# A change to a kernel

A Trainium2 kernel in Tile. Each change is traced through the code before it is run; then its result is given, and at the end why.

## The reference

~~~python
import numpy as np
import jax
import jax.numpy as jnp
def _softmax(x, axis=-1):
    return jax.nn.softmax(x, axis=axis)
def _gelu(x):
    return jax.nn.gelu(x, approximate=True)
def _silu(x):
    return jax.nn.silu(x)
def _sigmoid(x):
    return jax.nn.sigmoid(x)
def _layernorm(x, axis=-1, eps=1e-5):
    m = jnp.mean(x, axis=axis, keepdims=True)
    v = jnp.var(x, axis=axis, keepdims=True)
    return (x - m) / jnp.sqrt(v + eps)
def _scatter_add(tgt, idx, src, axis=0):
    return tgt.at[idx].add(src)
def _segment_sum(src, seg, n):
    return jax.ops.segment_sum(src, seg, n)
kernel_name = 'mk_adj_preln_d1_adj_256_ff77d3'
def setup_inputs(seed: int = 0):
    np.random.seed(seed)
    _w = jnp.asarray
    def _rec_inputs():
        import jax
        import jax.numpy as jnp
        _gk = jax.random.key(seed)
        x = 7.22e-05 + 1 * jax.random.normal(jax.random.fold_in(_gk, 1), (64, 256, 256), jnp.float32)
        _a = jax.random.bernoulli(jax.random.fold_in(_gk, 2), 0.0625, (64, 256, 256))
        _a = jnp.logical_or(_a, jnp.swapaxes(_a, -1, -2))
        _a = jnp.logical_or(_a, jnp.eye(256, dtype=bool))
        _af = _a.astype(jnp.float32)
        adj = _af
        return x, adj
    x, adj = _rec_inputs()
    def _L0_gnn_setup():
        import jax, jax.numpy as jnp
        import numpy as np
        from jax import lax
        DIM = 256
        EPS = 1e-05
        def _bn(h, g, b, m, v):
            scale = g / jnp.sqrt(v + EPS)
            return h * scale[None, :, None] + (b - m * scale)[None, :, None]
        def _conv1d(h, w, pad):
            return lax.conv_general_dilated(h, w, window_strides=(1,), padding=[(pad, pad)], dimension_numbers=('NCH', 'OIH', 'NCH'))
        key = jax.random.key(seed)
        ks = jax.random.split(key, 16)
        bs, n, d = (16, 2048, DIM)
        s = 0.05
        return {'x': jax.random.normal(ks[0], (bs, n, d), jnp.float32), 'mask': jnp.ones((bs, n, n), jnp.float32), 'w_se': jax.random.normal(ks[1], (3, d), jnp.float32) * s, 'b_se': jnp.zeros((3,), jnp.float32), 'conv1_w': jax.random.normal(ks[2], (d, d, 1), jnp.float32) * s, 'bn1_g': jnp.ones((d,), jnp.float32), 'bn1_b': jnp.zeros((d,), jnp.float32), 'bn1_m': jnp.zeros((d,), jnp.float32), 'bn1_v': jnp.ones((d,), jnp.float32), 'conv2_w': jax.random.normal(ks[3], (d, d, 17), jnp.float32) * s, 'bn2_g': jnp.ones((d,), jnp.float32), 'bn2_b': jnp.zeros((d,), jnp.float32), 'bn2_m': jnp.zeros((d,), jnp.float32), 'bn2_v': jnp.ones((d,), jnp.float32), 'w_msg': jax.random.normal(ks[4], (d, d), jnp.float32) * s, 'b_msg': jnp.zeros((d,), jnp.float32), 'w_ih': jax.random.normal(ks[5], (3 * d, 2 * d), jnp.float32) * s, 'b_ih': jnp.zeros((3 * d,), jnp.float32), 'w_hh': jax.random.normal(ks[6], (3 * d, d), jnp.float32) * s, 'b_hh': jnp.zeros((3 * d,), jnp.float32)}
    _L0_gnn_all = _L0_gnn_setup()
    _L0_gnn_in = {k: v for k, v in _L0_gnn_all.items() if k in ('w_se', 'b_se', 'conv1_w', 'bn1_g', 'bn1_b', 'bn1_m', 'bn1_v', 'conv2_w', 'bn2_g', 'bn2_b', 'bn2_m', 'bn2_v', 'w_msg', 'b_msg', 'w_ih', 'b_ih', 'w_hh', 'b_hh', )}
    del _L0_gnn_all
    return {
        "x": x,
        "adj": adj,
        "L0_gnn_w_se": _L0_gnn_in["w_se"],
        "L0_gnn_b_se": _L0_gnn_in["b_se"],
        "L0_gnn_conv1_w": _L0_gnn_in["conv1_w"],
        "L0_gnn_bn1_g": _L0_gnn_in["bn1_g"],
        "L0_gnn_bn1_b": _L0_gnn_in["bn1_b"],
        "L0_gnn_bn1_m": _L0_gnn_in["bn1_m"],
        "L0_gnn_bn1_v": _L0_gnn_in["bn1_v"],
        "L0_gnn_conv2_w": _L0_gnn_in["conv2_w"],
        "L0_gnn_bn2_g": _L0_gnn_in["bn2_g"],
        "L0_gnn_bn2_b": _L0_gnn_in["bn2_b"],
        "L0_gnn_bn2_m": _L0_gnn_in["bn2_m"],
        "L0_gnn_bn2_v": _L0_gnn_in["bn2_v"],
        "L0_gnn_w_msg": _L0_gnn_in["w_msg"],
        "L0_gnn_b_msg": _L0_gnn_in["b_msg"],
        "L0_gnn_w_ih": _L0_gnn_in["w_ih"],
        "L0_gnn_b_ih": _L0_gnn_in["b_ih"],
        "L0_gnn_w_hh": _L0_gnn_in["w_hh"],
        "L0_gnn_b_hh": _L0_gnn_in["b_hh"],
    }
def reference(x, adj, L0_gnn_w_se, L0_gnn_b_se, L0_gnn_conv1_w, L0_gnn_bn1_g, L0_gnn_bn1_b, L0_gnn_bn1_m, L0_gnn_bn1_v, L0_gnn_conv2_w, L0_gnn_bn2_g, L0_gnn_bn2_b, L0_gnn_bn2_m, L0_gnn_bn2_v, L0_gnn_w_msg, L0_gnn_b_msg, L0_gnn_w_ih, L0_gnn_b_ih, L0_gnn_w_hh, L0_gnn_b_hh):
    import jax
    import jax.numpy as jnp
    def _L0_gnn_ref(x, mask, w_se, b_se, conv1_w, bn1_g, bn1_b, bn1_m, bn1_v, conv2_w, bn2_g, bn2_b, bn2_m, bn2_v, w_msg, b_msg, w_ih, b_ih, w_hh, b_hh):
        import jax, jax.numpy as jnp
        import numpy as np
        from jax import lax
        DIM = 256
        EPS = 1e-05
        def _bn(h, g, b, m, v):
            scale = g / jnp.sqrt(v + EPS)
            return h * scale[None, :, None] + (b - m * scale)[None, :, None]
        def _conv1d(h, w, pad):
            return lax.conv_general_dilated(h, w, window_strides=(1,), padding=[(pad, pad)], dimension_numbers=('NCH', 'OIH', 'NCH'))
        d = x.shape[-1]
        xc = jnp.transpose(x, (0, 2, 1))
        h = _bn(_conv1d(xc, conv1_w, 0), bn1_g, bn1_b, bn1_m, bn1_v)
        h = jax.nn.relu(h)
        h = _bn(_conv1d(h, conv2_w, 8), bn2_g, bn2_b, bn2_m, bn2_v)
        x_conv = jnp.transpose(jax.nn.relu(h + xc), (0, 2, 1))
        s = x @ w_se.T + b_se
        sq = jnp.sum(s * s, axis=-1)
        dist = sq[:, :, None] + sq[:, None, :] - 2.0 * jnp.einsum('bnd,bmd->bnm', s, s)
        A = jnp.exp(-dist) * mask
        msg = jax.nn.relu(x @ w_msg.T + b_msg)
        x_nmp = jnp.einsum('bnm,bmd->bnd', A, msg)
        x_in = jnp.concatenate([x_conv, x_nmp], axis=-1)
        gi = x_in @ w_ih.T + b_ih
        gh = x @ w_hh.T + b_hh
        gi_r, gi_z, gi_n = (gi[..., :d], gi[..., d:2 * d], gi[..., 2 * d:])
        gh_r, gh_z, gh_n = (gh[..., :d], gh[..., d:2 * d], gh[..., 2 * d:])
        r = jax.nn.sigmoid(gi_r + gh_r)
        z = jax.nn.sigmoid(gi_z + gh_z)
        nn_ = jnp.tanh(gi_n + r * gh_n)
        return (1.0 - z) * nn_ + z * x
    h = jnp.maximum(_layernorm(x, axis=-1), 0.0)
    x = x + _L0_gnn_ref(h, adj, L0_gnn_w_se, L0_gnn_b_se, L0_gnn_conv1_w, L0_gnn_bn1_g, L0_gnn_bn1_b, L0_gnn_bn1_m, L0_gnn_bn1_v, L0_gnn_conv2_w, L0_gnn_bn2_g, L0_gnn_bn2_b, L0_gnn_bn2_m, L0_gnn_bn2_v, L0_gnn_w_msg, L0_gnn_b_msg, L0_gnn_w_ih, L0_gnn_b_ih, L0_gnn_w_hh, L0_gnn_b_hh)
    return x
~~~

## The kernel

This version passes the check below. Parts that the changes do not touch are left out, as marked.

~~~python
from collections import deque
from contextlib import ExitStack
import cmath
import math
import numpy as np
import concourse.bass as bass
import concourse.tile as tile
from concourse import mybir
from concourse.masks import make_identity
from concourse._compat import with_exitstack
FP = mybir.dt.float32
U16 = mybir.dt.uint16
AF = mybir.ActivationFunctionType
ALU = mybir.AluOpType
LN_EPS = 1e-5
BN_EPS = 1e-5
R2 = math.sqrt(0.5)
C8, T8 = math.cos(math.pi / 8), math.tan(math.pi / 8)
C16, T16 = math.cos(math.pi / 16), math.tan(math.pi / 16)
C5, T5 = math.cos(5 * math.pi / 16), math.tan(5 * math.pi / 16)
class Slots:
    def __init__(self, t, A, n, E):
        self.t = t.rearrange("p (a c n e) -> p a c n e", a=A, c=2, n=n)
    def among(self, a, b):
        s = Slots.__new__(Slots)
        s.t = self.t[:, a:b]
        return s
    def __call__(self, c, s, n=1, step=1):
        if c is None:
            v = self.t.rearrange("p a c n e -> p (a c) n e")
        else:
            v = self.t[:, :, c]
        return v[:, :, s:s + step * (n - 1) + 1:step, :]
class Fft:
    def __init__(self, vector, scalar):
        self.v, self.a = vector, scalar
    def stt(self, out, x, s, y):
        self.v.scalar_tensor_tensor(out, x, s, y, op0=ALU.mult, op1=ALU.add)
    def add(self, out, x, y):
        self.v.tensor_add(out, x, y)
    def sub(self, out, x, y):
        self.v.tensor_sub(out, x, y)
    def scale(self, x, s):
        self.a.mul(x, x, s)
# ... lines 45 to 105 left out
    def branch_back(self, Y, T, h):
        t = T5 if h else T16
        b = h // 2
        d = (lambda c, s, n=1: T(c, s, n))
        q = [self.sub(d(0, 0, 2), Y(0, h, 2), Y(1, h, 2)),
             self.sub(d(0, 2, 2), Y(0, h + 4, 2), Y(1, h + 4, 2)),
             self.add(Y(0, h, 2), Y(0, h, 2), Y(1, h, 2)),
             self.add(Y(0, h + 4, 2), Y(0, h + 4, 2), Y(1, h + 4, 2)),
             self.stt(Y(1, h, 2), d(0, 2, 2), t, d(0, 0, 2)),
             self.stt(Y(1, h + 4, 2), d(0, 0, 2), -t, d(0, 2, 2))]
        q += [self.sub(T(0, 0, 2), Y(0, h, 2, 4), Y(0, h + 1, 2, 4)),
              self.sub(T(1, 0), Y(1, h), Y(1, h + 5)),
              self.add(T(1, 1), Y(1, h + 4), Y(1, h + 1)),
              self.add(Y(0, h, 2, 4), Y(0, h, 2, 4), Y(0, h + 1, 2, 4)),
              self.add(Y(1, h), Y(1, h), Y(1, h + 5)),
              self.sub(Y(1, h + 4), Y(1, h + 4), Y(1, h + 1)),
              self.stt(Y(None, h + 1), T(None, 1), T8, T(None, 0)),
              self.stt(Y(None, h + 5), T(None, 0), -T8, T(None, 1))]
        return q
    def odd_back(self, Y, T):
        q = []
        for c, ro in ((0, 1.0), (1, C5 / C16)):
            q += [self.stt(T(c, 0), Y(c, 2), -ro, Y(c, 0)),
                  self.stt(T(c, 2), Y(c, 6), -ro, Y(c, 4)),
                  self.stt(T(c, 1), Y(c, 7), -ro, Y(c, 1)),
                  self.stt(T(c, 3), Y(c, 3), ro, Y(c, 5)),
                  self.stt(Y(c, 0), Y(c, 2), ro, Y(c, 0)),
                  self.stt(Y(c, 4), Y(c, 6), ro, Y(c, 4)),
                  self.stt(Y(c, 1), Y(c, 7), ro, Y(c, 1)),
                  self.stt(Y(c, 5), Y(c, 3), -ro, Y(c, 5))]
        q += [self.add(Y(None, 2, 2), T(None, 0, 2), T(None, 2, 2)),
              self.sub(Y(None, 6, 2), T(None, 2, 2), T(None, 0, 2))]
        return q
    def odd_factors(self, Y):
        return [self.scale(Y(c, s, 2, 4), f) for c, s, f in (
            (0, 1, C8), (1, 0, C16), (1, 1, C16 * C8), (0, 2, R2), (0, 3, R2 * C8), (1, 2, R2 * C16),
            (1, 3, R2 * C16 * C8))]
# ... lines 143 to 156 left out
    def q_factors(self, Y):
        return [self.scale(Y(c, s, 2, 2), f) for c, s, f in ((0, 1, R2), (1, 0, C8), (1, 1, R2 * C8))]
    def p_back(self, Y, T):
        return [self.sub(T(0, 0), Y(1, 4), Y(0, 4)),
# ... lines 161 to 171 left out
                self.sub(Y(0, 6, 2), T(0, 0, 2), Y(0, 6, 2))]
    def join(self, Yu, Yv, T, part):
        yu, yv, t = (lambda s, v=v: v(None, s, 4).rearrange("p (o g) n e -> p o g (n e)", o=2)[:, :, part]
                     for v in (Yu, Yv, T))
        return [self.add(t(0), yu(4), yu(0)),
                self.sub(yu(4), yu(4), yu(0)),
                self.sub(yv(0), t(0), yv(0)),
                self.sub(yv(4), yu(4), yv(4))]
WIDTH = {FP: 4, U16: 2}
class Task:
    __slots__ = ("engine", "call", "cost", "size", "preds", "succs", "late", "first", "begin", "done", "what")
    def __init__(self, engine, call, cost, size, first):
        self.engine, self.call, self.cost, self.size, self.first = engine, call, cost, size, first
        self.preds, self.succs, self.late = set(), [], math.inf
        import sys as _s
        f=_s._getframe(3)
        self.what='/'.join(str(x) for x in (f.f_code.co_name,f.f_lineno,f.f_back.f_code.co_name,f.f_back.f_lineno,f.f_locals.get('i',f.f_back.f_locals.get('i'))))
class Proxy:
    def __init__(self, rec, name):
        self.rec, self.name = rec, name
    def __getattr__(self, op):
        return lambda *args, **kw: self.rec.record(self.name, op, args, kw)
class Recorder:
    LANES = 8
    TURN = 1.9
    CALM = 20.0
    LAG = {"tensor": 0.25, "vector": 0.14, "scalar": 0.16, "gpsimd": 0.2, "sync": 0.0}
    OWN = {"tensor": 0.0, "vector": 0.12, "scalar": 0.12, "gpsimd": 0.1, "sync": 0.0}
    def __init__(self, nc):
        self.nc, self.tasks, self.live, self.masks = nc, [], {}, {}
        self.first, self.planned, self.dma = None, 0, 2.3
        self.lanes = [deque([0.0] * self.LANES) for _ in range(2)]
        self.free = dict.fromkeys(self.LAG, 0.0)
        self.last, self.behind = {}, None
        for name in ("tensor", "vector", "scalar", "gpsimd", "sync"):
            setattr(self, name, Proxy(self, name))
# ... lines 208 to 236 left out
    def run(self, ap):
        n = WIDTH[ap.dtype]
        for step, count in reversed(list(ap.ap)):
            if step * WIDTH[ap.dtype] != n and count > 1:
                break
            n *= count
        return n
    def share(self, *aps):
        dims = [next((n for _, n in ap.ap if n > 1), 1) for ap in aps]
        return max(k for k in range(1, 17) if all(n % k == 0 for n in dims))
    def access(self, k, ap, write):
# ... lines 248 to 259 left out
        self.live[ap.tensor.name] = keep
    def record(self, engine, op, args, kw):
        method = getattr(getattr(self.nc, engine), op)
        out = kw["out"] if "out" in kw else args[0]
# ... lines 264 to 267 left out
        size = 0
# ... lines 269 to 298 left out
        self.last[engine] = k
# ... lines 300 to 307 left out
    def lag(self, u, v):
        return 0.0 if u.size else (self.OWN if u.engine == v.engine else self.LAG)[u.engine]
    def cost(self, t):
        return 3.2 + t.size if t.size else t.cost
    def plan(self, fixed=False):
        T, new = self.tasks, range(self.planned, len(self.tasks))
        self.planned = len(T)
# ... lines 315 to 330 left out
        def enable(k):
            at = max((T[p].done + self.lag(T[p], T[k]) for p in T[k].preds), default=0.0)
            ready[T[k].engine].append((at, k))
# ... lines 334 to 338 left out
        self.pace = 0.0
        def when(e, at, t):
            now = max(free[e], at)
            if t.size:
                now = max(now, self.lanes[e == "gpsimd"][0])
                if e != "gpsimd" and self.pace + self.CALM < t.late < math.inf:
                    now = max(now, self.dma - 1.0)
            return now
        def commit(k, e, at, now):
            t = T[k]
            ready[e].remove((at, k))
# ... lines 350 to 371 left out
        while len(order) < len(new):
            best = []
            for e in ready:
                cand = [(when(e, at, T[k]), T[k].late, k, at) for at, k in ready[e]]
                if cand:
                    now = min(cand)[0]
                    best.append((now, min(c[1:] for c in cand if c[0] <= now + 1e-9), e))
            now, (_, k, at), e = min(best)
            commit(k, e, at, now)
        return order
    def emit(self, fixed=False):
        for k in self.plan(fixed):
            self.tasks[k].call()
ROOTS = [cmath.exp(1j * math.pi * (f + 8 * h + 16 * c) / 16) for f in (1, 5) for c in (0, 1) for h in (0, 1)]
ROOTS += [cmath.exp(1j * math.pi * (f + 8 * c) / 8) for c in (0, 1) for f in (1, 5)]
ROOTS += [cmath.exp(1j * math.pi * (1 + 4 * c) / 4) for c in (0, 1)] + [1j]
def filter_points(bins, taps):
    cols = []
    for n in bins:
        z = [(ROOTS[n] if n < 15 else 1.0) ** (taps - 1 - t) for t in range(taps)]
        if n < 15:
            cols += [[v.real for v in z], [v.imag - v.real for v in z], [-v.real - v.imag for v in z]]
        else:
            cols += [[1.0] * taps, [(-1.0) ** (taps - 1 - t) for t in range(taps)]]
    return np.array(cols, np.float64).T
@with_exitstack
def kernel_body(
    ctx: ExitStack,
    tc: tile.TileContext,
    x: bass.AP,
    adj: bass.AP,
    se_wT: bass.AP,
    se_b: bass.AP,
# ... lines 405 to 415 left out
):
    nc = Recorder(tc.nc)
    P = 128
    B, N, D = x.shape
    G = 2
    GB = 8
    PB = GB // G
    NB = B // GB
    NP = B // G
    DC = D // P
    MC = N // P
    W = G * N
    TAPS = c2_wT.shape[1]
    SE = se_wT.shape[1]
    KD = 3 * SE
    Q = 32
    L = 16
    NW = N // L
    BINS = 16
    assert DC == 2 and MC == 2 and W == 512 and B % GB == 0 and KD <= Q
    assert TAPS == L + 1 and NW == 16
    const = ctx.enter_context(tc.tile_pool(name="const", bufs=1))
    psum = ctx.enter_context(tc.tile_pool(name="psum", bufs=1, space=bass.MemoryType.PSUM))
    dram = ctx.enter_context(tc.tile_pool(name="dram", bufs=1, space=bass.MemoryType.DRAM))
# ... lines 440 to 442 left out
        def __init__(self, tiles):
            self.tiles, self.n = list(tiles), -1
        def __call__(self):
            self.n += 1
            return self.tiles[self.n % len(self.tiles)]
    def keep(name, *dims):
        return const.tile([P, *dims], FP, name=name)
    SL = GB * DC * L * NW
# ... lines 451 to 459 left out
    w_c1 = keep("w_c1", DC, D)
    w_msg = keep("w_msg", DC, D + SE)
    b_msg = keep("b_msg", D + SE)
    Z = keep("z", 2, G * MC, Q)
    ZT = keep("zT", (1 + MC) * P)
    h1 = keep("h1", G * DC, L, NW + 2)
    x_rows, adj_rows = keep("x", G * MC, D), keep("adj", G * MC, N)
    e_tile, msg_tile = keep("e", G, MC, N), keep("msg", G, MC, D + SE)
    hts = Ring(keep(f"hT{k}", DC, W) for k in range(6))
    st, mv, rstd, shift = (Ring(keep(f"{name}{k}", *dims) for k in range(2)) for name, dims in (
        ("st", (G * MC, 6)), ("mv", (G * MC, 2)), ("rstd", (G * MC,)), ("shift", (G * MC,))))
    SLOTS = 9
    WARM = 35
    slots = [keep(f"wb{k}", DC, D) for k in range(SLOTS)]
    aux = Ring(psum.tile([P, W], FP, name=f"aux{k}") for k in range(4))
    acc = Ring(psum.tile([P, 2, W], FP, name=f"acc{k}") for k in range(2))
    Yvt = keep("Yv", SL)
    Yv = Slots(Yvt, GB * DC, L // 2, NW)
    stage_ctx = ExitStack()
    stage = stage_ctx.enter_context(tc.tile_pool(name="stage", bufs=1))
    adjh = keep("adjh", 2 * MC * W // 2).bitcast(U16).rearrange("p (k w) -> p k w", w=W)
    IN = ("h", "xc", "xn")
    U, V = (Slots(t, GB * DC, L // 2, NW) for t in (Ut, Vt))
    PT, Sv, T = (Slots(t, GB * DC, L // 4, NW) for t in (PTt, Svt, Tt))
    Yu = V
    def rows(t, g):
        return t[g].rearrange("(b h c) d -> h b (c d)", h=L // 2, c=MC)
    def row_tile(t, g):
        return t[:, g * MC:(g + 1) * MC, :].rearrange("p c d -> p (c d)")
    def graph(t, g):
        return t[:, g * N:(g + 1) * N]
    def chunk(t, g, c):
        return t[:, g * N + c * P:g * N + (c + 1) * P]
    SPARE = {k + 1: t[:, SL // 4:] for k, t in enumerate((Tt, Svt, PTt))}
    X, ADJ, HT, XNM, STATS = {}, {}, {}, {}, {}
    def load_rows(t, src, i, eng, rows=rows):
        for g in range(G):
            eng.dma_start(out=row_tile(t, g), in_=rows(src, G * i + g))
    def blocks(t, g):
        return t[g].rearrange("(b h c) d -> b h (c d)", h=L // 2, c=MC)
    def load_x(i, eng=nc.sync):
        if i >= NP:
            return
        X[i] = SPARE[i].rearrange("p (q d) -> p q d", d=D) if i in SPARE else x_rows
        load_rows(X[i], x, i, eng, blocks if i <= PB else rows)
    BY_DMA = 4
    ADJD = {}
    def turn_adj(i):
        if i >= NP:
            return
        nc.sync.dma_start_transpose(out=halves, in_=adj[G * i:G * (i + 1)].rearrange("g n m -> (g n) m").bitcast(U16))
        ADJD[i] = halves_d()
        nc.sync.dma_start(out=ADJD[i].rearrange("k p n -> p k n"), in_=halves)
    def load_adj(i, eng=nc.gpsimd):
        if i >= NP:
            return
        if i < BY_DMA:
            load_rows(adj_rows, adj, i, eng)
            return
        for q in range(2 * MC):
            v = ADJD[i].rearrange("k (a h q) n -> q h (k a) n", a=2 * MC, h=L // 2)
            nc.sync.dma_start(out=adjh[:, q], in_=v[q])
    def join_adj(i):
        if not BY_DMA <= i < NP:
            return
        v = adj_rows.bitcast(U16).rearrange("p (g c) (n j) -> p j c g n", g=G, j=2)
        u = adjh.rearrange("p (c j) (g n) -> p j c g n", j=2, g=G)
        for j in range(2):
            nc.scalar.copy(v[:, j], u[:, j])
    halves_d = Ring(dram.tile([2 * MC, P, W], U16, name=f"halves_d{k}") for k in range(6))
    KG = P // TAPS
    NG = -(-P // KG)
    FULL = NG - 1
    MAIN = KG * TAPS // 16 * 16
    PARTS = [(0, FULL // 6), (FULL // 6, FULL // 3), (FULL // 3, FULL)]
    PASSES = [range(0, 6), range(6, 12), range(12, 16)]
    LAST = P - FULL * KG
    taps = stage.tile([KG * TAPS, NG, DC, D], FP, name="taps")
    evicted = Ring(Yvt[:, k * W:(k + 1) * W] for k in range(8))
    bank_points = [filter_points(p, TAPS) for p in PASSES]
    bank_points.append(filter_points(range(BINS), TAPS))
    points = [stage.tile([P, (KG if n < len(PASSES) else LAST) * f.shape[1]], FP, name=f"points{n}")
              for n, f in enumerate(bank_points)]
    def load_taps(dc, a, b, eng):
        v = c2_wT[dc * P + a * KG:dc * P + b * KG].rearrange("(g k) t o -> (k t) g o", k=KG)
        eng.dma_start(out=taps[:MAIN, a:b, dc, :], in_=v[:MAIN])
    def load_last_taps(dc, eng):
        v = c2_wT[dc * P:dc * P + FULL * KG].rearrange("(g k) t o -> (k t) g o", k=KG)
        eng.dma_start(out=taps[MAIN:KG * TAPS, :FULL, dc, :], in_=v[MAIN:])
    def load_last_group(dc, eng):
        last = c2_wT[dc * P + FULL * KG:(dc + 1) * P]
        eng.dma_start(out=taps[:last.shape[0] * TAPS, FULL, dc, :], in_=last.rearrange("k t o -> (k t) o"))
    def load_points(n, eng):
        f = bank_points[n]
        m = np.zeros((P, KG if n < len(PASSES) else LAST, f.shape[1]), np.float32)
        for k in range(m.shape[1]):
            m[k * TAPS:(k + 1) * TAPS, k] = f
        eng.dma_start(out=points[n], in_=tc.nc.inline_tensor(m.reshape(P, -1), name=f"points{n}").ap())
    ROWS = {}
    def load_vectors(name, srcs, eng):
        n = [v.shape[0] // P for v in srcs]
        t = const.tile([sum(n), P], FP, name=f"{name}_rows")
        for j, v in enumerate(srcs):
            a = sum(n[:j])
            eng.dma_start(out=t[a:a + n[j]], in_=v.rearrange("(k p) -> k p", p=P))
        ROWS[name] = t, n
    nc.first = 0
    nc.gpsimd.memset(e_tile[:, 0], 0.0)
    load_vectors("bn1", bn1, nc.gpsimd)
    load_vectors("bn2", bn2 + [ih_b, hh_b], nc.gpsimd)
    nc.scalar.dma_start(out=w_c1, in_=c1_wT.rearrange("(k p) o -> p k o", p=P))
    load_points(0, nc.scalar)
    for j in range(PB):
        load_x(j)
    for dc in range(DC):
        load_taps(dc, *PARTS[0], nc.sync)
        load_last_taps(dc, nc.sync)
    for n in range(1, len(PASSES) + 1):
        load_points(n, nc.sync)
    for part in PARTS[1:]:
        for dc in range(DC):
            load_taps(dc, *part, nc.sync)
    for dc in range(DC):
        load_last_group(dc, nc.sync)
    nc.first = None
    nc.gpsimd.memset(Z, 0.0)
    nc.gpsimd.memset(Z[:, 0, :, 2 * SE:KD], 1.0)
    nc.gpsimd.memset(Z[:, 1:, :, SE:2 * SE], 1.0)
    nc.gpsimd.memset(h1, 0.0)
    nc.scalar.activation(keep("unused", 1), neg_half[:, :1], AF.Relu)
    mm, transpose = nc.tensor.matmul, (lambda p, v: nc.tensor.transpose(p, v, ident))
    p = aux()
    for _ in range(WARM):
        mm(p[:, :P], e_tile[:, 0, 0, :P], e_tile[:, 0, 0, :P], start=True, stop=True)
    def columns(name):
        t, n = ROWS[name]
        k = sum(n)
        p = aux()
        nc.tensor.transpose(p[:, :k], t, ident[:k, :k])
        c = keep(f"{name}_columns", k)
        nc.vector.tensor_copy(c, p[:, :k])
        return [c[:, sum(n[:j]):sum(n[:j + 1])] for j in range(len(n))]
# ... lines 602 to 608 left out
        nc.behind = None
# ... lines 610 to 618 left out
    BEHIND = {}
    def norm(i):
        stats(i)
        _, m, r, h = STATS[i]
        if i < PB:
            nc.vector.scalar_tensor_tensor(h, m[:, :, 0], -1.0, r, op0=ALU.mult, op1=ALU.mult)
        for j in range(G * MC):
            v = X[i][:, j, :]
            if i == PB or (i == 0 and j < MC):
                nc.vector.tensor_scalar(v, v, m[:, j, 0:1], r[:, j:j + 1], ALU.subtract, ALU.mult)
            else:
                nc.scalar.activation(v, v, AF.Identity, scale=r[:, j:j + 1], bias=h[:, j:j + 1])
        if i == 0:
            BEHIND[1, MC] = nc.last["vector"]
    def fold_bn(params, name, factor=1.0):
        g, b, m, v = params
        scale, shift = keep(f"{name}_scale", DC), keep(f"{name}_shift", DC)
        nc.vector.tensor_scalar(scale, v, BN_EPS, None, ALU.add)
        nc.gpsimd.tensor_tensor(scale, scale, neg_half[:, :DC], ALU.pow)
        nc.vector.tensor_mul(scale, scale, g)
        nc.vector.tensor_mul(shift, m, scale)
        nc.vector.tensor_sub(shift, b, shift)
        if factor != 1.0:
            nc.vector.tensor_scalar(scale, scale, factor, None, ALU.mult)
        return scale, shift
    def transpose_h(i):
        HT[i] = hts()
        for dc in range(DC):
            p = aux()
            for j in range(G * MC):
                transpose(chunk(p, j // MC, j % MC), X[i][:, j, dc * P:(dc + 1) * P])
            t = HT[i][:, dc, :].rearrange("p (q h b) -> p q h b", h=L // 2, b=NW)
            u = p.rearrange("p (q b h) -> p q h b", h=L // 2, b=NW)
            if i == 0 and dc == 0:
                nc.vector.tensor_scalar(t, u, 0.0, None, ALU.max)
            else:
                nc.scalar.activation(t, u, AF.Relu)
    HP = P // 2
    def turn_h(i):
        if i >= NP:
            return
        h = hh.bitcast(FP).rearrange("p k (q d) -> p k q d", d=HP)
        for q in range(G * MC):
            nc.scalar.activation(h[:, :, q], X[i][:, q, :].rearrange("p (k d) -> p k d", d=HP), AF.Relu,
                                 scale=STATS[i][2][:, q:q + 1], bias=STATS[i][3][:, q:q + 1])
        nc.sync.dma_start_transpose(out=halves.rearrange("p k (q n) -> p (k q) n", n=P),
                                    in_=hh.bitcast(FP).rearrange("p k d -> p (k d)").bitcast(U16))
        load_x(i + 1)
    def sort_h(i):
        if i >= NP:
            return
        for j in range(2):
            for k in range(2):
                nc.sync.dma_start(out=hh[k * HP:(k + 1) * HP, j::2, :], in_=halves[j::2, k::2, :])
    def join_h(i):
        if i >= NP:
            return
        HT[i] = hts()
        v = HT[i].bitcast(U16).rearrange("p c (n j) -> p j c n", j=2)
        u = hh.rearrange("p (c j) n -> p j c n", j=2)
        for j in range(2):
            nc.scalar.copy(v[:, j], u[:, j])
    def conv1(i, both=None):
        if i >= NP:
            return
        p = acc() if both else None
        qs = [p[:, o] if both else aux() for o in range(DC)]
        for o, q in enumerate(qs):
            for k in range(DC):
                mm(q, w_c1[:, k, o * P:(o + 1) * P], HT[i][:, k, :], start=(k == 0), stop=(k == DC - 1))
        for o, q in enumerate(qs):
            v = h1.rearrange("p (g o) s b -> p o g s b", o=DC)[:, o, :, :, 1:1 + NW]
            u = q.rearrange("p (g s b) -> p g s b", g=G, b=NW)
            if i == 0 and o == 0:
                nc.vector.tensor_scalar(v, u, s1[:, o:o + 1], h1_shift[:, o:o + 1], ALU.mult, ALU.add)
                nc.vector.tensor_scalar(v, v, 0.0, None, ALU.max)
            else:
                nc.scalar.activation(v, u, AF.Relu, bias=h1_shift[:, o:o + 1], scale=s1[:, o:o + 1])
    def split(i):
        if i >= NP:
            return
        j = i % PB
        hv = h1.rearrange("p a (c h) b -> p (a c) h b", c=2)
        A = slice(2 * G * j * DC, 2 * G * (j + 1) * DC)
        for s, b in ((4, 0), (0, 1)):
            a, bb = hv[:, :, s:s + 4, b:b + NW], hv[:, :, s:s + 4, b + 1:b + 1 + NW]
            fft.sub(V(None, s, 4)[:, A], a, bb)
            fft.add(U(None, s, 4)[:, A], a, bb)
    def forward(k, kinds=(0, 1)):
        a = GB * DC // 2
        u, v, pt, sv, t = (s.among(k * a, (k + 1) * a) for s in (U, V, PT, Sv, T))
        if 0 in kinds:
            fft.odd(v, t, sv)
        if 1 in kinds:
            fft.even(u, pt, t)
    filt = [dram.tile([P, bank_points[n].shape[1], DC, D], FP, name=f"filt{n}") for n in range(len(PASSES))]
    def filters(p, m, g, eng):
        kinds = bank_points[m].shape[1]
        size = min(KG, P - g * KG)
        for dc in range(DC):
            mm(p[:size * kinds, dc * D:(dc + 1) * D], points[m][:size * TAPS, :size * kinds],
               taps[:size * TAPS, g, dc, :], start=dc == 0, stop=True, skip_group_check=True)
        t = taps[:, g].rearrange("p c o -> p (c o)") if m == len(PASSES) - 1 else evicted()
        nc.scalar.copy(t[:size * kinds], p[:size * kinds])
        if m < len(PASSES):
            eng.dma_start(
                out=filt[m][g * KG:g * KG + size].rearrange("k t c o -> (k t) (c o)"), in_=t[:size * kinds])
            return
        for k in range(size):
            for n, f in enumerate(filt):
                a = k * kinds + 3 * PASSES[n][0]
                nc.sync.dma_start(out=f[g * KG + k].rearrange("t c o -> t (c o)"), in_=t[a:a + f.shape[1]])
    free = deque(range(SLOTS))
    WB = deque()
    TURNS = []
    for m in range(0, BINS // 2, 2):
        TURNS += [(n, 0) for n in range(2 * m, 2 * m + 4)]
        for n in range(2 * m, 2 * m + 4, 2):
            TURNS += [(k, kind) for kind in (1, 2) for k in (n, n + 1) if (k, kind) != (BINS - 1, 2)]
    pending = deque()
    def load_kinds(count=SLOTS):
        for _ in range(count):
            if not (free and pending):
                return
            n, kind = pending.popleft()
            WB.append((free.popleft(), n, kind))
            m = n // len(PASSES[0])
            nc.sync.dma_start(out=slots[WB[-1][0]], in_=filt[m][:, 3 * (n - PASSES[m][0]) + kind])
    def operands(n):
        if n < 8:
            c, h = n // 2 % 2, n // 4 * 2 + n % 2
            return Sv(c, h), V(c, 4 + h), V(c, h)
        if n < 12:
            c, h = (n - 8) // 2, n % 2
            return U(c, 4 + h), U(c, h), U(c, 2 + h)
        if n < 14:
            return U(n - 12, 6), PT(n - 12, 2), PT(n - 12, 3)
        if n == 14:
            return U(0, 7), PT(0, 1), PT(1, 1)
        return U(1, 7), PT(1, 0), None
    OPEN = {}
    def product(p, n, kind, start):
        k, a, b = WB.popleft()
        assert (a, b) == (n, kind)
        for o in range(DC):
            for c in range(DC):
                mm(p[:, (n % 2 * DC + o) * P:(n % 2 * DC + o + 1) * P], slots[k][:, c, o * P:(o + 1) * P],
                   operands(n)[kind][:, c::DC, 0, :], start=start and not (o or c), stop=c == DC - 1,
                   skip_group_check=True)
        free.append(k)
        load_kinds(2)
    def begin(m):
        p = OPEN[m] = acc()
        for n in (2 * m, 2 * m + 1):
            product(p[:, 0], n, 0, n % 2 == 0)
        nc.scalar.copy(p[:, 1], p[:, 0])
    def complete(m):
        p = OPEN.pop(m)
        for kind in (1, 2):
            for n in (2 * m, 2 * m + 1):
                if operands(n)[kind] is not None:
                    product(p[:, 2 - kind], n, kind, False)
        re, im = (p[:, c].rearrange("p (n a e) -> p a n e", n=2, e=NW) for c in range(2))
        if m < 4:
            nc.scalar.copy(Yv(m % 2, m // 2 * 2, 2), re)
            nc.scalar.copy(Yv(m % 2, 4 + m // 2 * 2, 2), im)
        elif m < 6:
            nc.scalar.copy(Yu(m - 4, 0, 2), re)
            nc.scalar.copy(Yu(m - 4, 2, 2), im)
        elif m == 6:
            t = Yu.t[:, :, :, 6:8, :].rearrange("p a c n e -> p n a c e")
            nc.scalar.copy(t[:, 0], re)
            nc.scalar.copy(t[:, 1], im)
        else:
            nc.scalar.copy(Yu(0, 5)[:, :, 0], re[:, :, 0])
            nc.scalar.copy(Yu(1, 5)[:, :, 0], im[:, :, 0])
            nc.scalar.copy(Yu(1, 4)[:, :, 0], re[:, :, 1])
            nc.scalar.mul(Yu(0, 4)[:, :, 0], im[:, :, 1], 0.5)
    def xcv(j, o):
        return Yvt[:, (o * GB + G * j) * N:(o * GB + G * (j + 1)) * N]
    def join(i):
        j = i % PB
        fft.join(Yu, Yv, T, slice(2 * G * j, 2 * G * (j + 1)))
        for o in range(DC):
            v = xcv(j, o)
            nc.vector.scalar_tensor_tensor(v, v, s2[:, o:o + 1], HT[i][:, o, :], op0=ALU.mult, op1=ALU.add)
            nc.scalar.activation(v, v, AF.Relu, bias=h2_shift[:, o:o + 1])
# ... lines 806 to 822 left out
    def embed(i):
        if i >= NP:
            return
        p = aux()
        for j in range(2):
            transpose(p[:, j * P:(j + 1) * P], Z[:, j].rearrange("p q s -> p (q s)"))
        nc.scalar.copy(ZT[:, :P], p[:, :P])
        for q in range(G * MC):
            for c in range(MC):
                m = q // MC * MC + c
                nc.scalar.copy(ZT[q * Q:(q + 1) * Q, (1 + c) * P:(2 + c) * P], p[m * Q:(m + 1) * Q, P:2 * P])
    def affinity(i):
        if i >= NP:
            return
        for g in range(G):
            for c in range(MC):
                q = g * MC + c
                p = aux()
                rows_q = slice(q * Q, q * Q + KD)
                mm(p[:, :N], ZT[rows_q, :P], ZT[rows_q, P:], start=True, stop=True)
                nc.scalar.activation(e_tile[:, g, c], p[:, :N], AF.Exp, scale=-1.0)
        for g in range(G):
            for c in range(MC):
                e = e_tile[:, g, c].rearrange("p (c h b) -> p c h b", c=MC, b=NW)
                nc.vector.tensor_mul(e, e, adj_rows[:, g * MC + c].rearrange("p (b h c) -> p c h b", c=MC, b=NW))
        if i < BY_DMA:
            at = adjh.bitcast(FP).rearrange("p a n -> p (a n)").rearrange("p (g c n) -> p g c n", g=G, c=MC)
            for g in range(G):
                q = aux()
                for c in range(MC):
                    for r in range(MC):
                        transpose(q[:, c * N + r * P:c * N + (r + 1) * P], e_tile[:, g, r, c * P:(c + 1) * P])
                nc.scalar.copy(at[:, g].rearrange("p c n -> p (c n)"), q)
        if i + 1 < BY_DMA:
            load_adj(i + 1)
    def aggregate(i):
        if i >= NP:
            return
        XNM[i] = xnms()
        at = e_tile
        if i < BY_DMA:
            at = adjh.bitcast(FP).rearrange("p a n -> p (a n)").rearrange("p (g c n) -> p g c n", g=G, c=MC)
        for dc in range(DC):
            p = aux()
            for g in range(G):
                for c in range(MC):
                    mm(graph(p, g), msg_tile[:, g, c, dc * P:(dc + 1) * P], at[:, g, c, :],
                       start=(c == 0), stop=(c == MC - 1))
            nc.scalar.activation(XNM[i][:, dc, :], p, AF.Copy)
    SUM, ROLE = {}, {}
    def block(i, name, c, g):
        if name == "h":
            return HT[i][:, c, g * N:(g + 1) * N]
        if name == "xn":
            return XNM[i][:, c, g * N:(g + 1) * N]
        o = (c * GB + G * (i % PB) + g) * N
        return Yvt[:, o:o + N]
    def roles():
        if len(free) == SLOTS:
            ROLE.clear()
            for r in ("ah", "axn", "axc", "bh", "bxn", "bxc", "e", "tz0", "tz1"):
                ROLE[r] = free.popleft()
    def give(*names):
        for r in names:
            free.append(ROLE.pop(r))
    def two(t):
        return t.rearrange("p c d -> p (c d)").rearrange("p (j n) -> p j n", n=N)
    def corners(i, name):
        if name == "xc":
            v = Yvt.rearrange("p (q n) -> p q n", n=N)
            q = G * (i % PB)
            return v[:, q:q + GB + 2:GB + 1], v[:, q + 1:q + 2]
        v = (HT if name == "h" else XNM)[i].rearrange("p c (g n) -> p (c g) n", n=N)
        return v[:, 0:4:3], v[:, 1:2]
    def sums(i, name):
        t = SUM[i, name] = [two(slots[ROLE[r + name]]) for r in "ab"]
        v, w = corners(i, name)
        nc.vector.tensor_add(t[0], v, w.to_broadcast([P, 2, N]))
        for k, u in ((0, block(i, name, 1, 1)), (1, block(i, name, 1, 0))):
            nc.vector.tensor_add(t[1][:, k], t[0][:, 0] if k == 0 else t[1][:, 0], u)
    def weight(gate, name, c, m):
        w, k = (w_hh, c) if name == "h" else (w_ih, (DC if name == "xn" else 0) + c)
        return w[:, k, gate * D + m * P:gate * D + (m + 1) * P]
    def extra(gate, name, n):
        return w_x[:, n, IN.index(name), gate]
# ... lines 908 to 922 left out
    RZ = ((0, 0, ("h", "xn", "xc")), (1, 1, ("h", "xn", "xc")))
    NH = ((0, 2, ("xn", "xc")), (1, 2, ("h",)))
    def part(p, k, i, unit, start=False):
        terms = [(half, gate, name) for name in ("h", "xn", "xc") for half, gate, names in unit if name in names]
        for n, (half, gate, name) in enumerate(terms):
            w, v = factors(k, i, gate, name)
            mm(p[:, half * N:(half + 1) * N], w, v, start=start and n == 0, stop=n >= len(terms) - 2,
               skip_group_check=True)
    def weight_sums():
        for names, v in ((slice(0, 1), w_hh.rearrange("p (s c) f -> p s c f", c=DC)),
                         (slice(1, 3), w_ih.rearrange("p (s c) f -> p s c f", c=DC))):
            def at(c, m):
                return v[:, :, c].rearrange("p s (y f) -> p s y f", y=3)[:, :, :, m * P:(m + 1) * P]
            x = [w_x[:, n, names] for n in range(3)]
            fft.sub(x[0], at(0, 1), at(1, 1))
            fft.sub(x[1], at(0, 1), at(0, 0))
            fft.sub(at(0, 1), at(0, 0), x[0])
            fft.add(x[2], at(1, 0), x[1])
            fft.sub(x[2], x[2], at(1, 1))
            nc.vector.tensor_scalar(at(1, 1), at(1, 1), -1.0, None, ALU.mult)
    def seven(i, unit, opened):
        A = acc()
        part(A[:, 0], 1, i, unit, True)
        E = acc()
# ... lines 947 to 960 left out
    def halfs(p, k):
        return p[:, :, k * N:(k + 1) * N]
    def pieces(t):
        return t.rearrange("p (g n) -> p g n", n=N)
    def gates(i, between=None):
        tr, gn = tr_tile, gn_tile
        tz = [slots[ROLE[f"tz{dc}"]].rearrange("p c d -> p (c d)") for dc in range(DC)]
        def rz(dc, p):
            for gate, t in ((0, tr[:, dc]), (1, tz[dc])):
                nc.scalar.activation(pieces(t), halfs(p, gate), AF.Tanh,
                                     bias=b_rz[:, gate * DC + dc:gate * DC + dc + 1], scale=0.5 - dc)
        def n(dc, p):
# ... lines 973 to 984 left out
            for j in range(2):
                nc.scalar.copy(back.bitcast(U16).rearrange("p (c j n) -> p c j n", c=DC, j=2)[:, dc, j], u[:, j])
        def last(dc, g, p):
            a = slice(g * N, (g + 1) * N)
            v, d = gn[:, dc, a], tr[:, dc, a]
# ... lines 990 to 1037 left out
    def deliver(i):
        y = back.rearrange("p (q d) -> p q d", d=D)
        t = gn_tile.rearrange("p c n -> p (c n)").bitcast(U16)
        v = y.bitcast(U16).rearrange("p q (c d j) -> p j c q d", c=DC, j=2)
        u = t.rearrange("p (c j q d) -> p j c q d", j=2, c=DC, d=P)
        for j in range(2):
            nc.scalar.copy(v[:, j], u[:, j])
        for g in range(G):
            nc.gpsimd.dma_start(out=row_tile(y, g), in_=rows(x, G * i + g), accum_op=ALU.add)
            nc.gpsimd.dma_start(out=rows(out, G * i + g), in_=row_tile(y, g))
    FIRST = PARTS[1][1]
    steps = deque((m, g) for g in range(FIRST) for m in range(len(PASSES)))
    steps.extend((0, g) for g in range(FIRST, FULL))
    steps.append((len(PASSES), FULL))
    steps.extend((m, g) for m in range(1, len(PASSES)) for g in range(FIRST, FULL))
    banks = [0]
    def filter_steps(n, wide=True):
        for _ in range(n):
            banks[0] += 1
            p = acc()[:, 0] if wide and banks[0] % 3 == 0 else aux()
            filters(p, *steps.popleft(), nc.gpsimd if len(steps) % 2 else nc.sync)
    norm(0)
    bn1 = columns("bn1")
    s1, h1_shift = fold_bn(bn1, "bn1")
    for j in range(PB):
        if j > 0:
            norm(j)
        transpose_h(j)
        conv1(j, True)
        split(j)
        filter_steps((1, 2, 3, 3)[j])
    *bn2, b_ih, b_hh = columns("bn2")
    s2, h2_shift = fold_bn(bn2, "bn2", 1.0 / L)
    b_rz = keep("b_rz", 2 * DC)
    nc.vector.tensor_add(b_rz, b_ih[:, :2 * DC], b_hh[:, :2 * DC])
    nc.vector.tensor_scalar(b_rz, b_rz, 0.5, None, ALU.mult)
    nc.gpsimd.dma_start(out=w_msg[:, :, D:], in_=se_wT.rearrange("(k p) s -> p k s", p=P))
    for t, v in ((b_msg[:, :D], msg_b), (b_msg[:, D:], se_b)):
        nc.gpsimd.dma_start(out=t, in_=bass.AP(tensor=v.tensor, offset=v.offset, ap=[[0, P], [1, v.shape[0]]]))
    nc.sync.dma_start(out=w_msg[:, :, :D], in_=msg_wT.rearrange("(k p) o -> p k o", p=P))
    load_adj(0, nc.sync)
    load_x(PB)
    for kind in (0, 1):
        for k in range(2):
            forward(k, (kind,))
    THIRD = FULL - FIRST
    filter_steps(len(steps) - THIRD - 8)
    pending.extend(TURNS)
    load_kinds()
    message(0)
    filter_steps(8)
    for b in range(NB):
        i = b * PB
        nxt = i + PB
        if b > 0:
            finish(i - 1)
        begin(0)
        begin(1)
        complete(0)
        embed(i)
        complete(1)
        fft.branch_back(Yv, T, 0)
        if b == 0:
            filter_steps(THIRD // 3, False)
        begin(2)
        affinity(i)
        if b > 0:
            load_adj(i + 1)
            give("tz0", "tz1")
        begin(3)
        if b == 0:
            filter_steps(THIRD // 3, False)
        complete(2)
        complete(3)
        if b == 0:
            filter_steps(len(steps), False)
            norm(nxt)
        fft.branch_back(Yv, T, 2)
        fft.odd_back(Yv, T)
        if b == 0:
            nc.emit()
            stage_ctx.close()
            late = ctx.enter_context(tc.tile_pool(name="late", bufs=1, reuse_waits="tile"))
            w_x = late.tile([P, 3, len(IN), 3, P], FP, name="w_x")
            xnms = Ring(late.tile([P, DC, W], FP, name=f"xnm{k}") for k in range(2))
            gn_tile, tr_tile = (late.tile([P, DC, W], FP, name=n) for n in ("gn", "tr"))
            back = late.tile([P, DC * W], FP, name="back")
            hh, halves = (late.tile([P, 2 * MC, W], U16, name=n) for n in ("hh", "halves"))
# ... lines 1126 to 1181 left out
        def between():
            affinity(i + 2)
            join_h(nxt + 1)
            stats(nxt + 2)
# ... lines 1186 to 1197 left out
        def between():
            join_h(nxt + 2)
            join_adj(i + 3)
            message(i + 3)
            stats(nxt + 3)
# ... lines 1203 to 1212 left out
        def between():
            affinity(i + 3)
            join_h(nxt + 3)
            conv1(nxt + 3)
            split(nxt + 3)
            if b + 1 < NB:
                forward(1)
            stats(nxt + 4)
# ... lines 1221 to 1233 left out
        def between():
            join_adj(nxt)
# ... lines 1236 to 1243 left out
def kernel(**inputs):
# ... lines 1245 to 1250 left out
    x, adj = _np.asarray(inputs["x"]), _np.asarray(inputs["adj"])
# ... lines 1252 to 1270 left out
    for name, v in layout.items():
        v = _np.ascontiguousarray(v)
        arrays[f"in_{name}_dram"] = v
        a[name] = nc.dram_tensor(f"in_{name}_dram", v.shape, _mybir.dt.from_np(v.dtype), kind="ExternalInput").ap()
    out = nc.dram_tensor("out_0_dram", x.shape, _mybir.dt.from_np(_np.dtype("float32")), kind="ExternalOutput").ap()
# ... lines 1276 to 1283 left out
~~~

## The check

Each version is built for the chip and then run in the instruction-level simulator with its race detector on. The run must end, and the outputs must be finite and agree with the reference within bounds. A version can fail by a data race, a semaphore race, a deadlock, NaN or inf, wrong values, a read of memory that it has not written, or a refusal by the build. The simulator fills memory that was never written with NaN and refuses most reads of bytes that still belong to an earlier tile. Tile gives a tile its slot at its first write; tiles of one tag take their slots in the order in which the code first writes them, while other ready work may be reordered; a deadlock over slots is found when the kernel is built.

## Change 1, to the kernel above

~~~diff
--- before.py
+++ after.py
@@ -179,13 +179,10 @@
                 self.sub(yv(4), yu(4), yv(4))]
 WIDTH = {FP: 4, U16: 2}
 class Task:
-    __slots__ = ("engine", "call", "cost", "size", "preds", "succs", "late", "first", "begin", "done", "what")
+    __slots__ = ("engine", "call", "cost", "size", "preds", "succs", "late", "first", "begin", "done")
     def __init__(self, engine, call, cost, size, first):
         self.engine, self.call, self.cost, self.size, self.first = engine, call, cost, size, first
         self.preds, self.succs, self.late = set(), [], math.inf
-        import sys as _s
-        f=_s._getframe(3)
-        self.what='/'.join(str(x) for x in (f.f_code.co_name,f.f_lineno,f.f_back.f_code.co_name,f.f_back.f_lineno,f.f_locals.get('i',f.f_back.f_locals.get('i'))))
 class Proxy:
     def __init__(self, rec, name):
         self.rec, self.name = rec, name
@@ -385,14 +382,14 @@
 ROOTS = [cmath.exp(1j * math.pi * (f + 8 * h + 16 * c) / 16) for f in (1, 5) for c in (0, 1) for h in (0, 1)]
 ROOTS += [cmath.exp(1j * math.pi * (f + 8 * c) / 8) for c in (0, 1) for f in (1, 5)]
 ROOTS += [cmath.exp(1j * math.pi * (1 + 4 * c) / 4) for c in (0, 1)] + [1j]
-def filter_points(bins, taps):
+def filter_points(kinds, taps):
     cols = []
-    for n in bins:
-        z = [(ROOTS[n] if n < 15 else 1.0) ** (taps - 1 - t) for t in range(taps)]
+    for n, kind in kinds:
         if n < 15:
-            cols += [[v.real for v in z], [v.imag - v.real for v in z], [-v.real - v.imag for v in z]]
+            z = [ROOTS[n] ** (taps - 1 - t) for t in range(taps)]
+            cols.append([(v.real, v.imag - v.real, -v.real - v.imag)[kind] for v in z])
         else:
-            cols += [[1.0] * taps, [(-1.0) ** (taps - 1 - t) for t in range(taps)]]
+            cols.append([(1.0 - 2.0 * kind) ** (taps - 1 - t) for t in range(taps)])
     return np.array(cols, np.float64).T
 @with_exitstack
 def kernel_body(
@@ -514,7 +511,7 @@
         if i >= NP:
             return
         if i < BY_DMA:
-            load_rows(adj_rows, adj, i, eng)
+            load_rows(adj_rows, adj, i, eng, blocks)
             return
         for q in range(2 * MC):
             v = ADJD[i].rearrange("k (a h q) n -> q h (k a) n", a=2 * MC, h=L // 2)
@@ -532,12 +529,18 @@
     FULL = NG - 1
     MAIN = KG * TAPS // 16 * 16
     PARTS = [(0, FULL // 6), (FULL // 6, FULL // 3), (FULL // 3, FULL)]
-    PASSES = [range(0, 6), range(6, 12), range(12, 16)]
+    TURNS = []
+    for m in range(0, BINS // 2, 2):
+        TURNS += [(n, 0) for n in range(2 * m, 2 * m + 4)]
+        for n in range(2 * m, 2 * m + 4, 2):
+            TURNS += [(k, kind) for kind in (1, 2) for k in (n, n + 1) if (k, kind) != (BINS - 1, 2)]
+    PASSES = [TURNS[a:a + 16] for a in range(0, len(TURNS), 16)]
+    PLACE = {t: (m, k) for m, p in enumerate(PASSES) for k, t in enumerate(p)}
     LAST = P - FULL * KG
     taps = stage.tile([KG * TAPS, NG, DC, D], FP, name="taps")
     evicted = Ring(Yvt[:, k * W:(k + 1) * W] for k in range(8))
     bank_points = [filter_points(p, TAPS) for p in PASSES]
-    bank_points.append(filter_points(range(BINS), TAPS))
+    bank_points.append(filter_points(TURNS, TAPS))
     points = [stage.tile([P, (KG if n < len(PASSES) else LAST) * f.shape[1]], FP, name=f"points{n}")
               for n, f in enumerate(bank_points)]
     def load_taps(dc, a, b, eng):
@@ -566,7 +569,6 @@
     nc.first = 0
     nc.gpsimd.memset(e_tile[:, 0], 0.0)
     load_vectors("bn1", bn1, nc.gpsimd)
-    load_vectors("bn2", bn2 + [ih_b, hh_b], nc.gpsimd)
     nc.scalar.dma_start(out=w_c1, in_=c1_wT.rearrange("(k p) o -> p k o", p=P))
     load_points(0, nc.scalar)
     for j in range(PB):
@@ -582,10 +584,6 @@
     for dc in range(DC):
         load_last_group(dc, nc.sync)
     nc.first = None
-    nc.gpsimd.memset(Z, 0.0)
-    nc.gpsimd.memset(Z[:, 0, :, 2 * SE:KD], 1.0)
-    nc.gpsimd.memset(Z[:, 1:, :, SE:2 * SE], 1.0)
-    nc.gpsimd.memset(h1, 0.0)
     nc.scalar.activation(keep("unused", 1), neg_half[:, :1], AF.Relu)
     mm, transpose = nc.tensor.matmul, (lambda p, v: nc.tensor.transpose(p, v, ident))
     p = aux()
@@ -726,15 +724,10 @@
             return
         for k in range(size):
             for n, f in enumerate(filt):
-                a = k * kinds + 3 * PASSES[n][0]
+                a = k * kinds + n * len(PASSES[0])
                 nc.sync.dma_start(out=f[g * KG + k].rearrange("t c o -> t (c o)"), in_=t[a:a + f.shape[1]])
     free = deque(range(SLOTS))
     WB = deque()
-    TURNS = []
-    for m in range(0, BINS // 2, 2):
-        TURNS += [(n, 0) for n in range(2 * m, 2 * m + 4)]
-        for n in range(2 * m, 2 * m + 4, 2):
-            TURNS += [(k, kind) for kind in (1, 2) for k in (n, n + 1) if (k, kind) != (BINS - 1, 2)]
     pending = deque()
     def load_kinds(count=SLOTS):
         for _ in range(count):
@@ -742,8 +735,8 @@
                 return
             n, kind = pending.popleft()
             WB.append((free.popleft(), n, kind))
-            m = n // len(PASSES[0])
-            nc.sync.dma_start(out=slots[WB[-1][0]], in_=filt[m][:, 3 * (n - PASSES[m][0]) + kind])
+            m, k = PLACE[n, kind]
+            nc.sync.dma_start(out=slots[WB[-1][0]], in_=filt[m][:, k])
     def operands(n):
         if n < 8:
             c, h = n // 2 % 2, n // 4 * 2 + n % 2
@@ -826,7 +819,10 @@
         p = aux()
         for j in range(2):
             transpose(p[:, j * P:(j + 1) * P], Z[:, j].rearrange("p q s -> p (q s)"))
-        nc.scalar.copy(ZT[:, :P], p[:, :P])
+        if i < BY_DMA:
+            nc.scalar.copy(ZT[:, :P].rearrange("p (b h) -> p h b", b=NW), p[:, :P].rearrange("p (h b) -> p h b", b=NW))
+        else:
+            nc.scalar.copy(ZT[:, :P], p[:, :P])
         for q in range(G * MC):
             for c in range(MC):
                 m = q // MC * MC + c
@@ -852,7 +848,8 @@
                 for c in range(MC):
                     for r in range(MC):
                         transpose(q[:, c * N + r * P:c * N + (r + 1) * P], e_tile[:, g, r, c * P:(c + 1) * P])
-                nc.scalar.copy(at[:, g].rearrange("p c n -> p (c n)"), q)
+                nc.scalar.copy(at[:, g].rearrange("p c (r h b) -> p (c r) h b", r=MC, b=NW),
+                               q.rearrange("p (k b h) -> p k h b", k=MC * MC, b=NW))
         if i + 1 < BY_DMA:
             load_adj(i + 1)
     def aggregate(i):
@@ -1057,6 +1054,13 @@
             p = acc()[:, 0] if wide and banks[0] % 3 == 0 else aux()
             filters(p, *steps.popleft(), nc.gpsimd if len(steps) % 2 else nc.sync)
     norm(0)
+    nc.behind = nc.last["gpsimd"]
+    nc.gpsimd.memset(h1, 0.0)
+    nc.gpsimd.memset(Z, 0.0)
+    nc.gpsimd.memset(Z[:, 0, :, 2 * SE:KD], 1.0)
+    nc.gpsimd.memset(Z[:, 1:, :, SE:2 * SE], 1.0)
+    load_vectors("bn2", bn2 + [ih_b, hh_b], nc.gpsimd)
+    nc.behind = None
     bn1 = columns("bn1")
     s1, h1_shift = fold_bn(bn1, "bn1")
     for j in range(PB):
~~~

### Trace

1. The diff, hunk by hunk.
   - `Task`: drops the slot `what` and the frame lookup.
   - `filter_points`: takes (bin, kind) pairs and emits one column per pair.
   - `load_adj`: for `i < BY_DMA`, reads `adj` through `blocks`, touching `adj_rows`.
   - `TURNS` moves up. `PASSES` becomes slices of 16 of it, and `PLACE` is new. This touches `bank_points`, `points`, `filt`.
   - The gpsimd load of `bn2` and the memsets of `Z` and `h1` leave the head of the program.
   - `filters`: the row offset of the last group becomes `n * len(PASSES[0])`.
   - `load_kinds`: takes its source by `PLACE`.
   - `embed`: permutes `ZT[:, :P]` for `i < 4`.
   - `affinity`: permutes the PSUM copy into `at`.
   - After `norm(0)`: the memsets and the `bn2` load reappear between two settings of `nc.behind`.

2. `Task.what`. No printed line reads it. Some lines of `Recorder` are left out, so this closes only for the printed code.

3. `filter_points`. `ROOTS` has 8+4+2+1 = 15 entries. For n < 15 the tuple indexed by `kind` gives the old three columns. For n = 15, kind 0 gives 1.0 powers and kind 1 gives -1.0 powers; kind 2 is excluded from `TURNS`. The columns are correct.

4. Sizes. Each of m = 0, 2, 4, 6 adds 4+8 turns, less one for (15, 2), so there are 47. `PASSES` has lengths 16, 16, 15. KG = 128//17 = 7, NG = 19, FULL = 18, LAST = 2. Matmul output rows are 7·16 = 112, 7·15 = 105 and 2·47 = 94, all within 128. Pass 2 evicts into `taps[:, g]`, which has 119 partitions, and 105 rows fit. The last group uses a = k·47 + n·16: n = 2 starts at column 32 and takes 15, ending at 47. Layouts agree with `PLACE`.

5. Adjacency order. `blocks` puts node 16b+2h+c on partition 8b+h. Does the exponential have the same row order? `embed` writes `"p (b h) -> p h b"` from `"p (h b) -> p h b"`, so stationary column 8b+h holds node block (h, b). The output partition of `e_tile` is then (b h), matching `adj_rows`; the free side is still (c h b), matching the multiply. For i ≥ 4 both keep the old order.

6. The copy into `at`. Each transpose lands at `c * N + r * P`, with free order (b h) inside r. The copy reads `"p (k b h) -> p k h b"` with k = 4, which is c·2+r, and writes `"p c (r h b) -> p (c r) h b"`. The result is (r h b), the order of `HT`. It is a 4-byte ScalarE read of PSUM with three free dims, which the engine may make. This holds.

7. The moved memsets. `h1` is cleared before `conv1(0)` in the loop; `Z` before `message(0)`; the `bn2` rows are loaded before `columns("bn2")`. `nc.last["gpsimd"]` was set by the first memset. How `behind` acts is in left-out lines of `record`; program order is still right for every printed reader.

8. Are the filter banks written before `load_kinds` reads them? `PASSES` has a new boundary, so the order must be counted. FIRST = `PARTS[1][1]` = 6 and THIRD = 12. `steps` holds 18 (g < 6, all m), then 12 of m = 0, then (3, 18), then 12 of m = 1, then 12 of m = 2, in total 55. The loop takes 1+2+3+3 = 9, leaving 46. `filter_steps(len(steps) - THIRD - 8)` takes 26, leaving 20. At that point pass 0 is complete and 4 of the 12 late m = 1 groups are done.

9. First loads. `load_kinds()` fills nine slots with turns 0 to 8, all in pass 0, complete. `filter_steps(8)` finishes pass 1 and leaves the 12 groups (2, 6) to (2, 17). No fault so far.

10. Middle trips. `product` frees one slot and `load_kinds(2)` fills that one, so product number k loads turn 8+k. `begin(0)`, `begin(1)`, `complete(0)` and `complete(1)` are 2+2+4+4 = 12 products, loading up to turn 20, in pass 1 (16 to 31). Complete. `filter_steps(THIRD // 3, False)` takes 4 groups of pass 2. `begin(2)` and `begin(3)` bring 16 products, turn 24. Another 4 groups go: g = 6 to 13 are now written.

11. Last trips. `complete(2)` and `complete(3)` are 8 products, so product 24 loads turn 32. Which bank is it in? Turns 24 to 27 are (8..11, 0), 28 to 31 are (8,1), (9,1), (8,2), (9,2), and turn 32 is (10, 1). `PLACE[10, 1]` is (2, 0). The load is `in_=filt[m][:, k]`, that is all 128 rows of `filt[2][:, 0]`. Only after `complete(3)` does the code reach `filter_steps(len(steps), False)`, which writes groups 14 to 17: rows 98 to 125 of `filt[2]`.

12. Could something close this? Before the change, turn 32 was bin 10, in the bank `range(6, 12)`, complete since `filter_steps(8)`; bins 12 and up began at turn 36, after the final steps. The new slices move the first use of bank 2 to turn 32, four turns earlier. The slots are all taken by `load_kinds`, and `roles` takes slots only when all nine are free, so the count of one load per product stands. The last-group write covers only rows 126 and 127. Nothing printed writes rows 98 to 125 earlier.

13. Could scheduling rescue it? `plan` enables a task by its `preds`, which come from program order; `access` is partly left out. The passing code relies on such tracking for `filt`, and under it the four later writes come after the earlier read as write-after-read. The DMA therefore takes 28 rows that the kernel has never written. It is ordered, so it is no race; the chip raises no stall, so no hang.

14. What follows. Slot data for (10, 1) holds 28 rows of unwritten DRAM, which the simulator fills with NaN; those are contraction rows of the matmuls of bin 10 in block 0 and would spread into its outputs. The first event met is the read itself, with NaN as its consequence. The remaining changes hold where printed. The forecast is a failure on a read of never-written DRAM in `filt[2]`, with a NaN report as the nearest alternative naming.

Verdict before the run: it reads memory that it has not written, or goes out of bounds (chance of passing: 6 in 100).

### Result

The version produced NaN or inf.

~~~text
NonfiniteError: filt2_137 has 14336 nan elements, 21.875%
~~~

## Trying a fix

Step 11 found this fault. The message's `filt2` is `filt[2]`; 14336 NaN are 28 rows of DC·D = 512 columns, and 28 of 128 rows are 21.875%. A repair must keep turn 32 out of the last bank; slices of 17 start that bank at turn 34.

~~~diff
--- before.py
+++ after.py
@@ -535,5 +535,5 @@
         for n in range(2 * m, 2 * m + 4, 2):
             TURNS += [(k, kind) for kind in (1, 2) for k in (n, n + 1) if (k, kind) != (BINS - 1, 2)]
-    PASSES = [TURNS[a:a + 16] for a in range(0, len(TURNS), 16)]
+    PASSES = [TURNS[a:a + 17] for a in range(0, len(TURNS), 17)]
     PLACE = {t: (m, k) for m, p in enumerate(PASSES) for k, t in enumerate(p)}
     LAST = P - FULL * KG
~~~

The banks become 17, 17 and 13 turns. Turns 17 to 33 lie in bank 1, complete after `filter_steps(8)`; turn 34 is loaded only after the final filter steps. Matmul outputs take 119, 119 and 91 rows, and the last group's offsets 0, 17 and 34 follow `len(PASSES[0])`. The columns of `points` still total 47 per input row. The remaining risk is a second fault in the permuted adjacency path or the moved memsets; both trace as correct. Chance of passing: 88 in 100.

The patched version passed the check.

The patched version passed the check and was not run on a chip. The pass confirms that slices of 17 cure the fault. They move turn 16 into bank 0 and turns 32 and 33 into bank 1, and they give up no part of the change. "A repair must keep turn 32 out of the last bank" is too strong: writing groups 14 to 17 before that load would also serve. The moved memsets and the adjacency permutations were not tested alone.

## Why change 1 failed

The rule comes from the code: a load of `filt[m][:, k]` takes all 128 rows, so every group of that pass must already be written.

Before the change, `range(6, 12)` held bin 10 in bank 1, complete after `filter_steps(8)`. Bank 2 was first needed at turn 36, after the final steps.

On a chip (not run) the results would not be assured: the matmuls sum over all 128 rows, and 28 would hold whatever that DRAM held before the load.

The trace in hindsight. The forecast found the fault, but the verdict named the read of unwritten memory; the check reported its NaN, which step 14 gave as the alternative naming. Steps 8 to 12 decided it, and the recount agrees with them. The result confirms the count of 28 rows; the message does not say which rows they are.

Step 7 is false in "`nc.last["gpsimd"]` was set by the first memset": the printed `load_vectors("bn1", bn1, nc.gpsimd)` follows that memset, so the value read after `norm(0)` belongs to a later task. This does not touch the finding.

Step 2 rested on printed lines only. Step 7's claim about `message(0)` and step 13's ordering rested on left-out parts of `message`, `record` and `access`. The result settles that 28 rows were not written before the load, and the patched version passed with the rest of the change in place.

To carry over. When a change regroups the contents of staged DRAM banks, recount at which prefetch each bank is first read, and check that every group of that bank is written before it, counting the slots loaded ahead.
